# Attention phase: score and output matmuls moved to float32r high/low pairs, with PSUM unloading split between ScalarE and VectorE

A Trainium2 kernel in raw Bass, reviewed for correctness before it was run.

## The reference

~~~python
import numpy as np
import jax
import jax.numpy as jnp
def _softmax(x, axis=-1):
    return jax.nn.softmax(x, axis=axis)
def _gelu(x):
    return jax.nn.gelu(x, approximate=True)
def _silu(x):
    return jax.nn.silu(x)
def _sigmoid(x):
    return jax.nn.sigmoid(x)
def _layernorm(x, axis=-1, eps=1e-05):
    m = jnp.mean(x, axis=axis, keepdims=True)
    v = jnp.var(x, axis=axis, keepdims=True)
    return (x - m) / jnp.sqrt(v + eps)
def _scatter_add(tgt, idx, src, axis=0):
    return tgt.at[idx].add(src)
def _segment_sum(src, seg, n):
    return jax.ops.segment_sum(src, seg, n)
kernel_name = 'mk_xattn_ffn_d1_seqx_r4_cf1e5e'
def setup_inputs(seed: int=0):
    np.random.seed(seed)
    _w = jnp.asarray
    def _rec_inputs():
        import jax
        import jax.numpy as jnp
        _rk = jax.random.key(seed)
        x = -0.0002928 + 1 * jax.random.normal(jax.random.fold_in(_rk, 1), (16, 512, 256), jnp.float32)
        _lenS = 512 - jax.random.randint(jax.random.fold_in(_rk, 7), (16,), 0, max(1, 512 // 4) + 1, jnp.int32)
        _lenS2 = 64 - jax.random.randint(jax.random.fold_in(_rk, 8), (16,), 0, max(1, 64 // 4) + 1, jnp.int32)
        _ctx_1024P = jax.random.normal(jax.random.fold_in(_rk, 11), (16, 16, 256), jnp.float32)
        _ctx_1024c = jax.random.dirichlet(jax.random.fold_in(_rk, 511), 0.3 * jnp.ones((16,), jnp.float32), (16, 64))
        _ctx_1024t = jnp.einsum('bsk,bkd->bsd', _ctx_1024c, _ctx_1024P)
        _ctx_1024t = _ctx_1024t * jax.lax.rsqrt(jnp.mean(jnp.square(_ctx_1024t)) + 1e-12) * 0.953939
        ctx_1024 = -1.39393e-06 + 0.999914 * (_ctx_1024t + 0.3 * jax.random.normal(jax.random.fold_in(_rk, 611), (16, 64, 256), jnp.float32))
        return (x, ctx_1024)
    x, ctx_1024 = _rec_inputs()
    def _L0_xattn_setup():
        import jax, jax.numpy as jnp
        import numpy as np
        B, N, D_MODEL, H, DH = (2, 512, 256, 16, 64)
        SCALE = DH ** (-0.5)
        key = jax.random.key(seed)
        ks = jax.random.split(key, 6)
        def lin(k, fan_in, shape):
            return jax.random.normal(k, shape, dtype=jnp.float32) / np.sqrt(fan_in)
        return {'x': jax.random.normal(ks[0], (B, N, D_MODEL), dtype=jnp.float32), 'context': jax.random.normal(ks[1], (B, N, D_MODEL), dtype=jnp.float32), 'Wq': lin(ks[2], D_MODEL, (D_MODEL, H * DH)), 'Wk': lin(ks[3], D_MODEL, (D_MODEL, H * DH)), 'Wv': lin(ks[4], D_MODEL, (D_MODEL, H * DH)), 'Wo': lin(ks[5], H * DH, (H * DH, D_MODEL)), 'bo': jnp.zeros((D_MODEL,), dtype=jnp.float32)}
    _L0_xattn_all = _L0_xattn_setup()
    _L0_xattn_in = {k: v for k, v in _L0_xattn_all.items() if k in ('Wq', 'Wk', 'Wv', 'Wo', 'bo')}
    del _L0_xattn_all
    def _L0_ffn_setup():
        import jax, jax.numpy as jnp
        import numpy as np
        from jax import lax
        DIM = 256
        INTER = 128
        N_EXPERTS = 16
        TOPK = 4
        ROUTE_SCALE = 2.5
        VOCAB = 8000
        def _silu_and_mul(gu):
            gate, up = jnp.split(gu, 2, axis=-1)
            return jax.nn.silu(gate) * up
        key = jax.random.key(seed)
        ks = jax.random.split(key, 8)
        x = jax.random.normal(ks[0], (2, 128, DIM), dtype=jnp.float32)
        input_ids = jax.random.randint(ks[1], (2, 128), 0, VOCAB)
        s = 0.02
        gate_w = jax.random.normal(ks[2], (N_EXPERTS, DIM), dtype=jnp.float32) * s
        gate_b = jax.random.normal(ks[3], (N_EXPERTS,), dtype=jnp.float32) * s
        w13 = jax.random.normal(ks[4], (N_EXPERTS, 2 * INTER, DIM), dtype=jnp.float32) * s
        w2 = jax.random.normal(ks[5], (N_EXPERTS, DIM, INTER), dtype=jnp.float32) * s
        w13_s = jax.random.normal(ks[6], (2 * INTER, DIM), dtype=jnp.float32) * s
        w2_s = jax.random.normal(ks[7], (DIM, INTER), dtype=jnp.float32) * s
        return {'x': x, 'input_ids': input_ids, 'gate_w': gate_w, 'gate_b': gate_b, 'w13': w13, 'w2': w2, 'w13_s': w13_s, 'w2_s': w2_s}
    _L0_ffn_all = _L0_ffn_setup()
    _L0_ffn_in = {k: v for k, v in _L0_ffn_all.items() if k in ('input_ids', 'gate_w', 'gate_b', 'w13', 'w2', 'w13_s', 'w2_s')}
    del _L0_ffn_all
    return {'x': x, 'ctx_1024': ctx_1024, 'L0_xattn_Wq': _L0_xattn_in['Wq'], 'L0_xattn_Wk': _L0_xattn_in['Wk'], 'L0_xattn_Wv': _L0_xattn_in['Wv'], 'L0_xattn_Wo': _L0_xattn_in['Wo'], 'L0_xattn_bo': _L0_xattn_in['bo'], 'L0_ffn_input_ids': _L0_ffn_in['input_ids'], 'L0_ffn_gate_w': _L0_ffn_in['gate_w'], 'L0_ffn_gate_b': _L0_ffn_in['gate_b'], 'L0_ffn_w13': _L0_ffn_in['w13'], 'L0_ffn_w2': _L0_ffn_in['w2'], 'L0_ffn_w13_s': _L0_ffn_in['w13_s'], 'L0_ffn_w2_s': _L0_ffn_in['w2_s']}
def reference(x, ctx_1024, L0_xattn_Wq, L0_xattn_Wk, L0_xattn_Wv, L0_xattn_Wo, L0_xattn_bo, L0_ffn_input_ids, L0_ffn_gate_w, L0_ffn_gate_b, L0_ffn_w13, L0_ffn_w2, L0_ffn_w13_s, L0_ffn_w2_s):
    import jax
    import jax.numpy as jnp
    def _L0_xattn_ref(x, context, Wq, Wk, Wv, Wo, bo):
        import jax, jax.numpy as jnp
        import numpy as np
        B, N, D_MODEL, H, DH = (2, 512, 256, 16, 64)
        SCALE = DH ** (-0.5)
        b, n, _ = x.shape
        m = context.shape[1]
        q = (x @ Wq).reshape(b, n, H, DH)
        k = (context @ Wk * SCALE).reshape(b, m, H, DH)
        v = (context @ Wv).reshape(b, m, H, DH)
        scores = jnp.einsum('bihd,bjhd->bhij', q, k)
        attn = jax.nn.softmax(scores, axis=-1)
        out = jnp.einsum('bhij,bjhd->bihd', attn, v)
        out = out.reshape(b, n, H * DH)
        return out @ Wo + bo
    def _L0_ffn_ref(x, input_ids, gate_w, gate_b, w13, w2, w13_s, w2_s):
        import jax, jax.numpy as jnp
        import numpy as np
        from jax import lax
        DIM = 256
        INTER = 128
        N_EXPERTS = 16
        TOPK = 4
        ROUTE_SCALE = 2.5
        VOCAB = 8000
        def _silu_and_mul(gu):
            gate, up = jnp.split(gu, 2, axis=-1)
            return jax.nn.silu(gate) * up
        B, S, D = x.shape
        xt = x.reshape(-1, D)
        T = xt.shape[0]
        scores = jax.nn.sigmoid(xt.astype(jnp.float32) @ gate_w.T)
        biased = scores + gate_b
        _, idx = lax.top_k(biased, TOPK)
        w = jnp.take_along_axis(scores, idx, axis=-1)
        w = w / jnp.sum(w, axis=-1, keepdims=True)
        w = w * ROUTE_SCALE
        comb = jnp.zeros((T, N_EXPERTS), jnp.float32)
        comb = comb.at[jnp.arange(T)[:, None], idx].add(w)
        comb = comb.astype(x.dtype)
        def expert_body(y, args):
            w13_e, w2_e, c_e = args
            h = _silu_and_mul(xt @ w13_e.T)
            return (y + c_e[:, None] * (h @ w2_e.T), None)
        y, _ = lax.scan(expert_body, jnp.zeros_like(xt), (w13, w2, comb.T))
        y = y + _silu_and_mul(xt @ w13_s.T) @ w2_s.T
        return y.astype(x.dtype).reshape(B, S, D)
    x = x + _L0_xattn_ref(_layernorm(x, axis=-1), ctx_1024, L0_xattn_Wq, L0_xattn_Wk, L0_xattn_Wv, L0_xattn_Wo, L0_xattn_bo)
    x = x + _L0_ffn_ref(_layernorm(x, axis=-1), L0_ffn_input_ids, L0_ffn_gate_w, L0_ffn_gate_b, L0_ffn_w13, L0_ffn_w2, L0_ffn_w13_s, L0_ffn_w2_s)
    return x
_drawn_inputs = setup_inputs
def setup_inputs(seed=0):
    import zlib
    import numpy as np
    out = dict(_drawn_inputs(seed))
    spreads = {'L0_xattn_bo': (0.0, 0.1)}
    factors = {'L0_ffn_gate_w': 5.138,
     'L0_ffn_gate_b': 8.0,
     'L0_ffn_w13': 4.356,
     'L0_ffn_w2': 4.349,
     'L0_ffn_w13_s': 5.461,
     'L0_ffn_w2_s': 5.46}
    for name, (base, spread) in spreads.items():
        noise = np.random.default_rng([zlib.crc32(name.encode()), seed]).standard_normal(out[name].shape)
        drawn = base * np.exp(spread * noise) if base else spread * noise
        out[name] = jnp.asarray(drawn.astype(out[name].dtype))
    for name, factor in factors.items():
        out[name] = (out[name] * factor).astype(out[name].dtype)
    return out
~~~

## The kernel before

This version passed the check below.

Parts that the change does not touch are left out, as marked.

~~~python
from contextlib import ExitStack
import concourse.bass as bass
from concourse import mybir
F32 = mybir.dt.float32
F32R = mybir.dt.float32r
I32 = mybir.dt.int32
U32 = mybir.dt.uint32
ALU = mybir.AluOpType
ACT = mybir.ActivationFunctionType
AX = mybir.AxisListType
P = 128
B, N, D = 16, 512, 256
H, DH = 16, 64
C = 64
KD = D // P
PAIRS = H // 2
HC = H * C
TILES = B * N // P
TPB = N // P
E, I, TOPK = 16, 128, 4
EA = E + 1
SCALE = DH ** -0.5
ROUTE_SCALE = 2.5
TOK = B * N
STEP = 2 * P
ROOM = TOK + STEP
ROW = D + 1 + EA
ID, CW = D, D + 1
E_BODY = 8
STEPS = (TOK * TOPK + E * (STEP - 1)) // STEP + TOK // STEP
STEPS += -STEPS % E_BODY
SUMS = TOK + STEP
EPS = 1e-5
BODY = 2 * TPB
DRAIN = 6
TURNS = TILES // BODY
NEVER = 3.0e38
def build(nc, x, ctxT, wq, wk, wv, wo, bo, gateT, gate_b, w13, w2, w13_s, w2_s, sums):
    x_t = x.rearrange("b (t p) d -> (b t) p d", p=P)
    scratch = {
        "k": nc.dram_tensor("keys_scratch", [B, P, PAIRS, C], F32).ap(),
        "v": nc.dram_tensor("values_scratch", [B, P, PAIRS, C], F32).ap(),
        "queue": nc.dram_tensor("queue_scratch", [EA * ROOM + STEP, ROW], F32).ap(),
        "table": nc.dram_tensor("table_scratch", [3, 2 * P], I32).ap(),
        "ends": nc.dram_tensor("ends_scratch", [EA, 1], I32).ap(),
    }
    with ExitStack() as outer:
        ident = outer.enter_context(nc.sbuf_tensor("ident", [P, P], F32))
        ones = outer.enter_context(nc.sbuf_tensor("ones", [P, P], F32))
        counts = outer.enter_context(nc.sbuf_tensor("counts", [P, EA], F32))
# ... lines 51 to 64 left out
QUARTER = [["T0", "T1", "G0"], ["G1", "G2", "G3"], ["U0", "U1"], ["U2", "U3"]]
PREP_ORDER = ["T0", "T1", "G0", "G1", "G2", "G3", "U0", "U1", "U2", "U3"]
def side_jobs(m):
    names = ["PL"] if m % 2 == 0 and 0 <= m - 6 < TILES else []
    names += [name for name, lag in (("RT", 2), ("XT", 1)) if 0 <= m - lag < TILES]
    names += QUARTER[m % TPB] if m + TPB - m % TPB < TILES else []
    return names + (["O"] if m < TILES else [])
def jobs_before(m):
    return len(PREP_ORDER) + sum(len(side_jobs(w)) for w in range(m))
TOK_PER_TURN = BODY * P
PER_TURN = jobs_before(3 * BODY) - jobs_before(2 * BODY)
class Job:
    def __init__(self, turn, at):
        self.count, self.before, self.bank = turn * PER_TURN + (at + 1), turn * (PER_TURN // 2) + at // 2, at % 2
        self.first = isinstance(turn, int) and turn == 0 and at < 2
def side_job(i, u, name):
    if isinstance(i, int):
        m = i * BODY + u
        return Job(0, jobs_before(m) + side_jobs(m).index(name))
    m = 2 * BODY + u
    return Job(i, jobs_before(m) + side_jobs(m).index(name) - 2 * PER_TURN)
def prep_job(i, u, name):
    if isinstance(i, int) and i * BODY + u < TPB:
        return Job(0, PREP_ORDER.index(name))
    quarter = [name in q for q in QUARTER].index(True)
    return side_job(i, u // TPB * TPB - TPB + quarter, name)
def valid(i, u, d):
    return 0 <= i * BODY + u + d < TILES if isinstance(i, int) else True
def prepares(i, u):
    return not isinstance(i, int) or i * BODY + u + TPB - u % TPB < TILES
def after_first(i, u):
    return not isinstance(i, int) or i * BODY + u >= 1
def phase_a(nc, ctx, x_t, ctxT, wq, wk, wv, wo, bo, gateT, gate_b, ident, ones, counts, scratch, sums):
    k_d, v_d, queue_d = (scratch[k] for k in ("k", "v", "queue"))
    x1_d = sums[0:TOK].rearrange("(n p) d -> n p d", p=P)
    shared_d = queue_d[0:TOK].rearrange("(n p) d -> n p d", p=P)
    def sb(name, shape, dt=F32):
        return ctx.enter_context(nc.sbuf_tensor(name, shape, dt))
    def sem(name):
        return ctx.enter_context(nc.semaphore(name))
    bo_b = sb("bo_b", [P, D])
    gb_b = sb("gb_b", [P, 2, E])
    gate = sb("gate", [P, KD, E])
    minus_half = sb("minus_half", [P, 2])
    eps = sb("eps", [P, 2])
    waited_pool = sb("waited_pool", [P, 1])
    waited = sb("waited", [P, 2, 1])
    wqT = sb("wqT", [P, PAIRS, D])
    wo_s = sb("wo_s", [P, PAIRS, D])
    wk_s = sb("wk_s", [P, KD, H * DH])
    wv_s = sb("wv_s", [P, KD, H * DH])
    ctx_s = sb("ctx_s", [P, KD, B * C])
    kv_stage = sb("kv_stage", [P, 4, N])
    xin = sb("xin", [P, 4, D])
    xres = sb("xres", [P, 2, D])
    xn = sb("xn", [P, 2, TPB, D])
    xnT = sb("xnT", [P, 2, KD, N])
    kbd = sb("kbd", [P, 2, PAIRS, P])
    vbd = sb("vbd", [P, 2, PAIRS, P])
    G = sb("G", [P, 2, KD, HC])
    U = sb("U", [P, 2, PAIRS, D])
    probs = sb("probs", [P, 2, HC])
    probsT = sb("probsT", [P, 2, PAIRS, P])
    x1 = sb("x1", [P, 2, D])
    rows = sb("rows", [P, BODY, ROW])
    zeros = sb("zeros", [P, STEP // P, D])
    xn2T = sb("xn2T", [P, 2, KD, P])
    rowmax = sb("rowmax", [P, 2, H])
    rowneg = sb("rowneg", [P, 2, H])
    rowsum = sb("rowsum", [P, 2, H])
    rowinv = sb("rowinv", [P, 2, H])
    bn = sb("bn", [P, 2, 2, 6])
    mv = sb("mv", [P, 2, 2, 2])
    veps = sb("veps", [P, 2, 2])
    rstd = sb("rstd", [P, 2, 2])
# ... lines 140 to 158 left out
    S = ctx.enter_context(nc.psum_tensor("S", [P, 2, HC], F32))
    PT = ctx.enter_context(nc.psum_tensor("PT", [P, PAIRS, P], F32))
    side = ctx.enter_context(nc.psum_tensor("side", [P, 2, N], F32))
# ... lines 162 to 191 left out
    maxima_ready = sem("maxima_ready")
    exp_done = sem("exp_done")
    inv_ready = sem("inv_ready")
    probs_ready = sem("probs_ready")
    residual_ready = sem("residual_ready")
    scored = sem("scored")
    biased_ready = sem("biased_ready")
    top_ready = sem("top_ready")
    picked_ready = sem("picked_ready")
    weight_ready = sem("weight_ready")
    wsum_ready = sem("wsum_ready")
    PT_full = sem("PT_full")
    probsT_ready = sem("probsT_ready")
    side_full = sem("side_full")
    side_read = [sem("side_read0"), sem("side_read1")]
    routed = sem("routed")
    CONSTS = 16 * (4 + 2)
    block = ctx.enter_context(nc.Block())
    def unloaded(eng, job):
        eng.wait_ge(side_read[job.bank], job.before + 1)
    def bank_free(eng, job):
        if not job.first:
            eng.wait_ge(side_read[job.bank], job.before)
    @block.sync
    def _(sp):
        for to, of in (wk_s, wk), (wv_s, wv):
            sp.dma_start(to[:], of.rearrange("(k p) n -> p k n", p=P)).then_inc(wkv_in, 16)
        sp.dma_start(ctx_s[:], ctxT.rearrange("(k p) n -> p k n", p=P)).then_inc(wkv_in, 16)
        for m in range(4):
# ... lines 221 to 227 left out
        for m in range(4, 8):
            sp.wait_ge(xn_ready, m - 3)
            sp.dma_start(xin[:, m % 4], x_t[m]).then_inc(xin_in[m % 4], 16)
        for j in range(4 * PAIRS):
            to, pair, half = (k_d, v_d)[j // (2 * PAIRS)], j // 2 % PAIRS, j % 2
            sp.wait_ge(proj_read, j + 1)
            sp.dma_start(to[half * 8:half * 8 + 8, :, pair, :].rearrange("b p c -> p b c"),
                         kv_stage[:, j % 4].rearrange("p (b c) -> p b c", c=C)).then_inc(kv_stored[j % 4], 16)
        for s in range(4):
            sp.wait_ge(kv_stored[s], 16 * PAIRS)
        def load_kv(b, s):
            for h in range(2):
                rows = slice(h * DH, h * DH + DH)
                sp.dma_start(kbd[rows, s, :, h * C:h * C + C], k_d[b, rows]).then_inc(kv_in[s], 16)
                sp.dma_start(vbd[rows, s, :, h * C:h * C + C], v_d[b, rows]).then_inc(kv_in[s], 16)
# ... lines 243 to 246 left out
        def step(i, u):
            n = i * BODY + u
            if u % TPB == 0 and valid(i, u, 2 * TPB):
                b = i * 2 + u // TPB
                sp.wait_ge(side_full, prep_job(i, u, "U3").count)
                load_kv(b + 2, u // TPB)
            if valid(i, u, 8):
                sp.wait_ge(xn_ready, n + 5)
                sp.dma_start(xin[:, u % 4], x_t[n + 8]).then_inc(xin_in[u % 4], 16)
            if valid(i, u, 1):
                if after_first(i, u):
                    unloaded(sp, side_job(i, u - 1, "O"))
                sp.dma_start(xres[:, (u + 1) % 2], x_t[n + 1]).then_inc(xres_in[(u + 1) % 2], 16)
            if valid(i, u, -2):
                unloaded(sp, side_job(i, u - 2, "O"))
                sp.dma_start(x1_d[n - 2], x1[:, u % 2]).then_inc(x1_stored[u % 2], 16)
            if valid(i, u, -7):
# ... lines 264 to 275 left out
    def _(pe):
        pe.wait_ge(wkv_in, 48)
        for j in range(4 * PAIRS):
            w, pair, half = (wk_s, wv_s)[j // (2 * PAIRS)], j // 2 % PAIRS, j % 2
            if j >= 4:
                pe.wait_ge(proj_read, j - 3)
            for k in range(KD):
                mm = pe.matmul(S[:, j // 2 % 2, j % 2 * N:j % 2 * N + N], w[:, k, pair * P:pair * P + P],
                               ctx_s[:, k, half * N:half * N + N], start=(k == 0), stop=(k == KD - 1))
            mm.then_inc(proj_full, 1)
        pe.wait_ge(proj_read, 4 * PAIRS)
        pe.wait_ge(consts_in, CONSTS)
        pe.wait_ge(consts_set, 1)
        def prepare(name, s, job, tiles, loads):
            j, o = int(name[1]), side[:, job.bank]
            bank_free(pe, job)
            if name[0] == "T":
                pe.wait_ge(xn_ready, tiles)
                for t in range(TPB):
                    mm = pe.transpose(o[:, t * P:t * P + P], xn[:, s, t, j * P:j * P + P], ident[:])
            elif name[0] == "G":
                k, half = j // 2, j % 2
                pe.wait_ge(kv_in[s], loads)
                for q in range(PAIRS // 2):
                    pair = half * (PAIRS // 2) + q
                    mm = pe.matmul(o[:, q * P:q * P + P], wqT[:, pair, k * P:k * P + P], kbd[:, s, pair, :],
                                   start=True, stop=True)
            else:
                pe.wait_ge(kv_in[s], loads)
                for q in range(2):
                    mm = pe.matmul(o[:, q * D:q * D + D], vbd[:, s, 2 * j + q, :], wo_s[:, 2 * j + q, :],
                                   start=True, stop=True)
            mm.then_inc(side_full, 1)
        def scores(u):
            s, t = u // TPB % 2, u % TPB
            for half in range(2):
                for k in range(KD):
                    mm = pe.matmul(S[:, u % 2, half * N:half * N + N], xnT[:, s, k, t * P:t * P + P],
                                   G[:, s, k, half * N:half * N + N], start=(k == 0), stop=(k == KD - 1))
            mm.then_inc(S_full, 1)
        for name in PREP_ORDER:
            prepare(name, 0, prep_job(0, 0, name), TPB, 64)
        unloaded(pe, prep_job(0, 0, "U2"))
        unloaded(pe, prep_job(0, 0, "U3"))
        scores(0)
        scores(1)
        def step(i, u):
            n = i * BODY + u
            if valid(i, u, 0):
                pe.wait_ge(probs_ready, n + 1)
                if after_first(i, u):
                    pe.wait_ge(probsT_ready, n * 2)
                for pair in range(PAIRS):
                    mm = pe.transpose(PT[:, pair, :], probs[:, u % 2, pair * P:pair * P + P], ident[:])
                    if pair % 4 == 3:
                        mm.then_inc(PT_full, 1)
            if valid(i, u, 2):
                pe.wait_ge(exp_done, n + 1)
                if (u + 2) % TPB == 0:
                    unloaded(pe, prep_job(i, u + 2, "G3"))
                scores(u + 2)
            if u % 2 == 0 and valid(i, u, -6):
                job = side_job(i, u, "PL")
                bank_free(pe, job)
                s = (u - 6) // 2 % 2
                pe.wait_ge(before_step, i * BODY + (u - 4))
                o = side[:, job.bank, 0:2 * E]
                pe.matmul(o, earlier[:], picked[:, s].rearrange("p t e -> p (t e)"), start=True, stop=False)
                pe.matmul(o, ones[:], before[:, s].rearrange("p t e -> p (t e)"), start=False, stop=True)\
                    .then_inc(side_full, 1)
            if valid(i, u, -2):
                job = side_job(i, u, "RT")
                bank_free(pe, job)
                unloaded(pe, side_job(i, u - 1, "XT"))
                for k in range(KD):
                    mm = pe.matmul(side[:, job.bank, 0:E], xn2T[:, u % 2, k, :], gate[:, k, :],
                                   start=(k == 0), stop=(k == KD - 1))
                mm.then_inc(side_full, 1)
            if valid(i, u, -1):
                job = side_job(i, u, "XT")
                bank_free(pe, job)
                pe.wait_ge(xn2_ready, n)
                for k in range(KD):
                    mm = pe.transpose(side[:, job.bank, k * P:k * P + P], rows[:, (u - 1) % BODY, k * P:k * P + P], ident[:])
                mm.then_inc(side_full, 1)
            if prepares(i, u):
                q = u // TPB + 1
                for name in QUARTER[u % TPB]:
                    prepare(name, q % 2, side_job(i, u, name), i * BODY + (TPB * q + TPB), i * 64 + (64 * (q // 2) + 64))
            if valid(i, u, 0):
                job = side_job(i, u, "O")
                bank_free(pe, job)
                pe.wait_ge(probsT_ready, n * 2 + 2)
                for pair in range(PAIRS):
                    mm = pe.matmul(side[:, job.bank, 0:D], probsT[:, u % 2, pair, :], U[:, u // TPB % 2, pair, :],
                                   start=(pair == 0), stop=(pair == PAIRS - 1))
                mm.then_inc(side_full, 1)
        turns(pe, BODY, TURNS, DRAIN, step)
    @block.scalar
    def _(act):
        SPLITS = (9, 12, 16, 16)
        for j in range(4 * PAIRS):
            act.wait_ge(proj_full, j + 1)
            if j >= 4:
                act.wait_ge(kv_stored[j % 4], 16 * (j // 4))
            act.mul(kv_stage[:, j % 4], S[:, j // 2 % 2, j % 2 * N:j % 2 * N + N],
                    SCALE if j < 2 * PAIRS else 1.0).then_inc(proj_read, 1)
        def unload(name, s, job):
            j, o = int(name[1]), side[:, job.bank]
            act.wait_ge(side_full, job.count)
            if name[0] == "T":
                act.copy(xnT[:, s, j, :], o).then_inc(side_read[job.bank], 1)
            elif name[0] == "G":
                k, half = j // 2, j % 2
                act.copy(G[:, s, k, half * N:half * N + N], o).then_inc(side_read[job.bank], 1)
            else:
                act.copy(U[:, s, 2 * j:2 * j + 2, :], o.rearrange("p (q d) -> p q d", q=2))\
                   .then_inc(side_read[job.bank], 1)
        def exponentials(u, tiles, heads):
            act.wait_ge(maxima_ready, tiles)
            for h in heads:
                last = act.activation(probs[:, u % 2, h * C:h * C + C], S[:, u % 2, h * C:h * C + C], ACT.Exp,
                                      bias=rowneg[:, u % 2, h:h + 1], accum_out=rowsum[:, u % 2, h:h + 1])
            if heads[-1] == H - 1:
                last.then_inc(exp_done, 1)
        for name in PREP_ORDER:
            unload(name, 0, prep_job(0, 0, name))
        exponentials(0, 1, range(H))
        def step(i, u):
            n = i * BODY + u
            if valid(i, u, 0):
                for half in range(2):
                    act.wait_ge(PT_full, n * 2 + (half + 1))
                    pairs = slice(half * PAIRS // 2, (half + 1) * PAIRS // 2)
                    act.copy(probsT[:, u % 2, pairs], PT[:, pairs]).then_inc(probsT_ready, 1)
            if valid(i, u, 1):
                exponentials(u + 1, n + 2, range(0, SPLITS[0]))
            if valid(i, u, -2):
                job = side_job(i, u, "RT")
                act.wait_ge(side_full, job.count)
                act.activation(explog[:, (u - 2) // 2 % 2, u % 2], side[:, job.bank, 0:E], ACT.Exp, scale=-1.0)\
                   .then_inc(side_read[job.bank], 1)
            if valid(i, u, -1):
                job = side_job(i, u, "XT")
                act.wait_ge(side_full, job.count)
                act.copy(xn2T[:, (u - 1) % 2], side[:, job.bank, 0:D].rearrange("p (k t) -> p k t", k=KD))\
                   .then_inc(side_read[job.bank], 1)
            names = QUARTER[u % TPB] if prepares(i, u) else []
            for j in range(3):
                if valid(i, u, 1) and SPLITS[j] < SPLITS[j + 1]:
                    exponentials(u + 1, n + 2, range(SPLITS[j], SPLITS[j + 1]))
                if j < len(names):
                    unload(names[j], (u // TPB + 1) % 2, side_job(i, u, names[j]))
        turns(act, BODY, TURNS, DRAIN, step)
    @block.gpsimd
    def _(pool):
        def pool_wait(signal, value):
            pool.wait_ge(signal, value)
            pool.tensor_tensor(waited_pool[:], eps[:, 0:1], eps[:, 0:1], ALU.add)
        pool.memset(kbd[:], 0.0)
        pool.memset(vbd[:], 0.0).then_inc(bd_zero, 1)
        pool.memset(minus_half[:], -0.5)
        pool.memset(eps[:], EPS)
        pool.memset(ones[:], 1.0)
        pool.memset(before[:, 1], 0.0)
# ... lines 441 to 466 left out
        for m in range(8):
            reciprocal_deviation(m % 2, slice(1, 2), m + 1)
        pool.wait_ge(consts_in, CONSTS)
        residual(0, 16)
        def step(i, u):
            n = i * BODY + u
            norms = slice(0 if valid(i, u, -1) else 1, 2 if valid(i, u, 8) else 1)
            if norms.start < norms.stop:
                reciprocal_deviation(u % 2, norms, n + 9)
            if u % 2 and valid(i, u, -5):
                s = (u - 5) // 2 % 2
                pool.wait_ge(routed, i * (BODY // 2) + (u - 3) // 2)
                if valid(i, u, -9):
                    unloaded(pool, side_job(i, u - 3, "PL"))
                pool.tensor_tensor(before[:, s, 0], before[:, 1 - s, 1], picked[:, 1 - s, 1], ALU.add).then_inc(before_step, 1)
                pool.wait_ge(before_step, i * BODY + (u - 4))
# ... lines 483 to 501 left out
    def _(dve):
        def wait_on_copy(sem, value, of):
            dve.wait_ge(sem, value)
            dve.tensor_copy(waited[:, 0:of.shape[1]], of)
        def first_stats(u, loads):
            dve.wait_ge(xin_in[u % 4], loads)
            return dve.bn_stats(bn[:, u % 2, 1], xin[:, u % 4])
        def normalise(to, of, slot, norm):
            return dve.tensor_scalar(to, of, mv[:, slot, norm, 0:1], rstd[:, slot, norm:norm + 1], ALU.subtract, ALU.mult)
        def maxima(u, tiles):
            dve.wait_ge(S_full, tiles)
            dve.tensor_reduce(rowmax[:, u % 2], S[:, u % 2].rearrange("p (h c) -> p h c", c=C), AX.X, ALU.max).then_inc(max_ready, 1)
            dve.wait_ge(max_ready, tiles)
            dve.tensor_scalar(rowneg[:, u % 2], rowmax[:, u % 2], -1.0, None, ALU.mult).then_inc(maxima_ready, 1)
        def divide(u, tiles):
            p = probs[:, u % 2].rearrange("p (h c) -> p h c", c=C)
            dve.wait_ge(exp_done, tiles)
            dve.reciprocal(rowinv[:, u % 2], rowsum[:, u % 2]).then_inc(inv_ready, 1)
            dve.wait_ge(inv_ready, tiles)
            dve.tensor_tensor(p, p, rowinv[:, u % 2].unsqueeze(2).to_broadcast([P, H, C]), ALU.mult)\
               .then_inc(probs_ready, 1)
        for m in range(8):
            first_stats(m, 16 * (m // 4 + 1)).then_inc(bn_done, 1)
            dve.wait_ge(bn_done, m + 1)
            dve.bn_aggr(mv[:, m % 2, 1], bn[:, m % 2, 1]).then_inc(stats_ready, 1)
            dve.wait_ge(rstd_ready, m + 1)
            normalise(xn[:, m // TPB, m % TPB], xin[:, m % 4], m % 2, 1).then_inc(xn_ready, 1)
        dve.wait_ge(consts_in, CONSTS)
        maxima(0, 1)
        maxima(1, 2)
        divide(0, 1)
        def route(i, u, c):
            s = (u - 4) // 2 % 2
            unloaded(dve, side_job(i, u - 1, "RT"))
            dve.tensor_scalar(denom[:], explog[:, s], 1.0, None, ALU.add).then_inc(scored, 1)
            dve.wait_ge(scored, c * 2 + 1)
            dve.reciprocal(score[:], denom[:]).then_inc(scored, 1)
            dve.wait_ge(scored, c * 2 + 2)
            dve.tensor_tensor(biased[:], score[:], gb_b[:], ALU.add).then_inc(biased_ready, 1)
            wait_on_copy(biased_ready, c + 1, biased[:, 0:1, 0:1])
# ... lines 542 to 563 left out
        def queue_slots(i, u, c):
            s = (u - 6) // 2 % 2
            job = side_job(i, u, "PL")
            dve.wait_ge(side_full, job.count)
            dve.tensor_tensor(place[:], side[:, job.bank, 0:2 * E].rearrange("p (t e) -> p t e", t=2), first_row[:],
                              ALU.add).then_inc(side_read[job.bank], 1)
            unloaded(dve, job)
            dve.tensor_tensor(placed[:], place[:], picked[:, s], ALU.mult).then_inc(place_step, 1)
# ... lines 572 to 581 left out
        def step(i, u):
            n = i * BODY + u
            second, first = valid(i, u, -1), valid(i, u, 8)
            norms = slice(0 if second else 1, 2 if first else 1)
            if second:
                job = side_job(i, u - 1, "O")
                s = (u - 1) % 2
                dve.wait_ge(side_full, job.count)
                dve.wait_ge(residual_ready, n)
                if valid(i, u, -3):
                    dve.wait_ge(x1_stored[s], i * (8 * BODY) + 16 * ((u - 1) // 2))
                dve.tensor_tensor(x1[:, s], side[:, job.bank, 0:D], xres[:, s], ALU.add).then_inc(side_read[job.bank], 1)
                unloaded(dve, job)
                last = dve.bn_stats(bn[:, u % 2, 0], x1[:, s])
            if first:
                last = first_stats(u, i * 32 + 16 * (u // 4 + 3))
            if second or first:
                last.then_inc(bn_done, 1)
                wait_on_copy(bn_done, n + 9, bn[:, u % 2, norms, 0:1])
                if second:
                    last = dve.bn_aggr(mv[:, u % 2, 0], bn[:, u % 2, 0])
                if first:
                    last = dve.bn_aggr(mv[:, u % 2, 1], bn[:, u % 2, 1])
                last.then_inc(stats_ready, 1)
            if u % 2 == 0 and valid(i, u, -6):
                queue_slots(i, u, i * (BODY // 2) + (u - 6) // 2)
            if second or first:
                dve.wait_ge(rstd_ready, n + 9)
            if second:
                if valid(i, u, -9):
                    dve.wait_ge(queued[(u - 1) % BODY], i * (16 * TOPK) + 16 * TOPK * ((u - 9) // BODY + 1))
                    dve.wait_ge(shared_queued[(u - 1) % BODY], i * 16 + 16 * ((u - 9) // BODY + 1))
                normalise(rows[:, (u - 1) % BODY, 0:D], x1[:, (u - 1) % 2], u % 2, 0).then_inc(xn2_ready, 1)
            if first:
                normalise(xn[:, u // TPB % 2, u % TPB], xin[:, u % 4], u % 2, 1).then_inc(xn_ready, 1)
            if u % 2 == 0 and valid(i, u, -4):
                route(i, u, i * (BODY // 2) + (u - 4) // 2)
            if valid(i, u, 2):
                maxima(u + 2, n + 3)
            if valid(i, u, 1):
                divide(u + 1, n + 2)
        turns(dve, BODY, TURNS, DRAIN, step)
E_TURNS = STEPS // E_BODY
SHARED = TOK // STEP // E_BODY
PER_SHARED = E // SHARED
def e_turns(eng, drain, step):
    for u in range(E_BODY):
        step(0, u, True)
    with eng.Fori(1, SHARED) as i:
        for u in range(E_BODY):
            step(i, u, True)
    with eng.Fori(SHARED, E_TURNS - 1) as i:
# ... lines 634 to 639 left out
HALVES = STEP // P
def phase_e(nc, ctx, w13, w2, w13_s, w2_s, ident, ones, counts, scratch, out_sums):
    queue_d, table_d, ends_d = (scratch[k] for k in ("queue", "table", "ends"))
    CHUNKS = 2
    def sb(name, shape, dt=F32):
        return ctx.enter_context(nc.sbuf_tensor(name, shape, dt))
    def sem(name):
        return ctx.enter_context(nc.semaphore(name))
    w13_hl = sb("w13_hl", [P, EA, KD, 2, 2 * I], F32R)
    w2_hl = sb("w2_hl", [P, EA, 2, D], F32R)
    stage = sb("stage", [P, 2, 3, D])
    steps_t = sb("steps_t", [1, 6 * P], I32)
    X = sb("X", [P, E_BODY, HALVES, ROW])
    xT_hl = sb("xT_hl", [P, 2, 2, KD, STEP], F32R)
    gated = sb("gated", [P, 2, HALVES, I])
    hid = sb("hid", [P, 2, HALVES, I])
# ... lines 656 to 683 left out
    XT = ctx.enter_context(nc.psum_tensor("XT", [P, 2, KD, STEP], F32))
    UP = ctx.enter_context(nc.psum_tensor("UP", [P, 2, HALVES, 2 * I], F32))
    HT = ctx.enter_context(nc.psum_tensor("HT", [P, 2, 2 * STEP], F32))
    Y = ctx.enter_context(nc.psum_tensor("Y", [P, 2, HALVES, D], F32))
    N_PS, CUM = HT[0:EA, 1, STEP:STEP + P], HT[:, 1, STEP + P:STEP + P + 2 * EA]
# ... lines 689 to 720 left out
    def ok(i, u, d):
        return 0 <= i * E_BODY + u + d < STEPS if isinstance(i, int) else True
    def loads(i, u):
        return i * 16 + 16 * (u // E_BODY + 1)
    def adds(i, u):
        return i * (16 * E_BODY) + 32 * (u // 2 + 1)
    def first_row(i, u):
        m = i * E_BODY + u
        return steps_t[0:1, bass.ds(m, 1)]
    def expert(i, u):
        m = i * E_BODY + (2 * P + u)
        return steps_t[0:1, bass.ds(m, 1)]
    def order(i, u):
        m = i * E_BODY + (4 * P + u)
        return steps_t[0:1, bass.ds(m, 1)]
    def staged(i, u):
        q = u * PER_SHARED // E_BODY + 1
        return i * PER_SHARED + q, q % 2, i * (16 * PER_SHARED) + 32 * (q // 2 + 1)
    def splits(u):
        return u * PER_SHARED % E_BODY == 0
    @block.sync
    def _(sp):
        def load_weights(s, a, b):
            sp.dma_start(stage[:, s, 0:KD], a).then_inc(stage_in[s], 16)
            sp.dma_start(stage[:, s, KD], b).then_inc(stage_in[s], 16)
        def load_rows(i, u, row):
            if ok(i, u, -E_BODY):
# ... lines 748 to 750 left out
        def step(i, u, shared):
            if shared:
                load_rows(i, u, i * (E_BODY * STEP) + u * STEP)
                if splits(u):
# ... lines 755 to 758 left out
                    load_weights(s, a, b)
            else:
                load_rows(i, u, sp.value_load(first_row(i, u), min_val=0, max_val=EA * ROOM))
        def w13_q(q):
            return w13[:, bass.ds(q - 1, 1)].rearrange("(k p) a n -> p k (a n)", p=P)
        def w2_q(q):
            return w2[:, bass.ds(q - 1, 1)].rearrange("p a n -> p (a n)")
        load_weights(0, w13_s.rearrange("(k p) n -> p k n", p=P), w2_s)
        for u in range(E_BODY):
# ... lines 768 to 794 left out
    def _(pe):
# ... lines 796 to 800 left out
        def transposes(i, u):
# ... lines 802 to 804 left out
            pe.wait_ge(rows_in[u % E_BODY], loads(i, u))
            for k in range(KD):
                for t in range(HALVES):
                    mm = pe.transpose(XT[:, u % 2, k, t * P:t * P + P], X[:, u % E_BODY, t, k * P:k * P + P], ident[:])
            mm.then_inc(xt_full, 1)
        transposes(0, 0)
        transposes(0, 1)
        def step(i, u, shared):
# ... lines 813 to 816 left out
            if ok(i, u, 0):
                e = 0 if shared else pe.value_load(expert(i, u), min_val=0, max_val=EA - 1)
                if ok(i, u, -2):
                    pe.wait_ge(hid_ready, m - 1)
                pe.wait_ge(x_low, m + 1)
                passes = [(xh, wh, k) for xh, wh in ((0, 0), (0, 1), (1, 0)) for k in range(KD)]
                for t in range(HALVES):
                    for xh, wh, k in passes:
                        mm = pe.matmul(UP[:, u % 2, t], xT_hl[:, u % 2, xh, k, t * P:t * P + P],
                                       w13_hl[:, bass.ds(e, 1), k, wh, :].rearrange("p a n -> p (a n)"),
                                       start=((xh, wh, k) == passes[0]), stop=((xh, wh, k) == passes[-1]))
                mm.then_inc(up_full, 1)
            if ok(i, u, 2):
                transposes(i, u + 2)
            if ok(i, u, -1):
# ... lines 832 to 834 left out
                for t in range(HALVES):
                    mm = pe.transpose(HT[:, (u - 1) % 2, t * P:t * P + P], hid[:, (u - 1) % 2, t], ident[:])
                mm.then_inc(ht_full, 1)
            if ok(i, u, -2):
                e = 0 if shared else pe.value_load(expert(i, u - 2), min_val=0, max_val=EA - 1)
                if ok(i, u, -4):
                    pe.wait_ge(y_ready, m - 3)
                pe.wait_ge(ht_low, m - 1)
                for t in range(HALVES):
                    for hh, wh in ((0, 0), (0, 1), (1, 0)):
                        mm = pe.matmul(Y[:, u % 2, t], hidT_hl[:, u % 2, hh, t * P:t * P + P],
                                       w2_hl[:, bass.ds(e, 1), wh, :].rearrange("p a d -> p (a d)"),
                                       start=(hh + wh == 0), stop=(hh == 1))
                mm.then_inc(y_full, 1)
        e_turns(pe, 3, step)
    @block.scalar
    def _(act):
        def high_weights(q, s, loads):
            act.wait_ge(stage_in[s], loads)
            act.copy(w13_hl[:, bass.ds(q, 1), :, 0], stage[:, s:s + 1, 0:KD]).then_inc(w_high, 1)
            act.copy(w2_hl[:, bass.ds(q, 1), 0], stage[:, s:s + 1, KD]).then_inc(w_high, 1)
        high_weights(0, 0, 32)
        def x_highs(i, u):
            m = i * E_BODY + u
            act.wait_ge(xt_full, m + 1)
            if ok(i, u, -2):
                act.wait_ge(up_full, m - 1)
            act.copy(xT_hl[:, u % 2, 0], XT[:, u % 2]).then_inc(x_high, 1)
        x_highs(0, 0)
        x_highs(0, 1)
        def step(i, u, shared):
# ... lines 866 to 873 left out
            if ok(i, u, -1):
                act.wait_ge(ht_full, m)
                if ok(i, u, -3):
                    act.wait_ge(y_full, m - 2)
                act.copy(hidT_hl[:, (u - 1) % 2, 0], HT[:, (u - 1) % 2, 0:STEP]).then_inc(ht_high, 1)
            if ok(i, u, -2):
                act.wait_ge(y_full, m - 1)
                if ok(i, u, -6):
                    act.wait_ge(added[u % 2], adds(i, u - 6))
                act.copy(y[:, (u - 2) % 4], Y[:, u % 2]).then_inc(y_ready, 1)
            if shared and splits(u):
                high_weights(*staged(i, u))
        e_turns(act, 3, step)
    @block.vector
    def _(dve):
# ... lines 889 to 910 left out
        dve.tensor_scalar(offset[:], sums[:, 0], float(ROOM), None, ALU.mult)
        then(dve.tensor_tensor(within[:], number[:], sums[:, 1], ALU.subtract))
        then(dve.scalar_tensor_tensor(out=masked[:], in0=within[:], scalar=float(STEP), in1=used[:], op0=ALU.mult, op1=ALU.mult))
        then(dve.tensor_scalar(opening[:], masked[:], 0.0, None, ALU.is_equal))
        dve.scalar_tensor_tensor(out=table[:, 2], in0=opening[:], scalar=32.0, in1=waits[:], op0=ALU.mult, op1=ALU.add)
        dve.tensor_tensor(table[:, 0], masked[:], offset[:], ALU.add)
        dve.tensor_scalar(table[:, 1], sums[:, 0], float(EA - 1), None, ALU.min).then_inc(table_ready, 1)
        def low_weights(q, s, highs):
            dve.wait_ge(w_high, highs)
            dve.tensor_tensor(w13_hl[:, bass.ds(q, 1), :, 1], stage[:, s:s + 1, 0:KD], w13_hl[:, bass.ds(q, 1), :, 0].bitcast(F32),
                              ALU.subtract).then_inc(w_low, 1)
            dve.tensor_tensor(w2_hl[:, bass.ds(q, 1), 1], stage[:, s:s + 1, KD], w2_hl[:, bass.ds(q, 1), 0].bitcast(F32),
                              ALU.subtract).then_inc(w_low, 1)
        low_weights(0, 0, 2)
        def x_lows(i, u):
            m = i * E_BODY + u
            dve.wait_ge(x_high, m + 1)
            dve.tensor_tensor(xT_hl[:, u % 2, 1], XT[:, u % 2], xT_hl[:, u % 2, 0].bitcast(F32), ALU.subtract).then_inc(x_low, 1)
        x_lows(0, 0)
        x_lows(0, 1)
        def step(i, u, shared):
# ... lines 932 to 946 left out
            if ok(i, u, -1):
                dve.wait_ge(ht_high, m)
                dve.tensor_tensor(hidT_hl[:, (u - 1) % 2, 1], HT[:, (u - 1) % 2, 0:STEP],
                                  hidT_hl[:, (u - 1) % 2, 0].bitcast(F32), ALU.subtract).then_inc(ht_low, 1)
            if shared and splits(u):
                q, s, _ = staged(i, u)
# ... lines 953 to 993 left out
def kernel(**inputs):
# ... lines 995 to 1015 left out
    for name, value in arrays.items():
        value = np.ascontiguousarray(value)
        feeds[f"in_{name}"] = value
        args[name] = nc.dram_tensor(f"in_{name}", value.shape, mybir.dt.from_np(value.dtype), kind="ExternalInput").ap()
    args["sums"] = nc.dram_tensor("out_y", (SUMS, D), F32, kind="ExternalOutput").ap()
# ... lines 1021 to 1024 left out
~~~

## The change

The attention phase ran its score and output products as plain fp32 matmuls. This version splits each of the four operands (normalised x, G, U and the transposed probabilities) into a float32r high part and a float32r residual, and forms each product from three float32r passes: high·high, high·low and low·high. ScalarE copies the high part out of PSUM, then VectorE subtracts it from the same PSUM data to write the low part and releases the bank. This is the scheme the expert phase already uses, so accuracy should stay close to fp32 at a lower TensorE cost.

~~~diff
--- before.py
+++ after.py
@@ -87,8 +87,12 @@
     if isinstance(i, int) and i * BODY + u < TPB:
         return Job(0, PREP_ORDER.index(name))
     quarter = [name in q for q in QUARTER].index(True)
     return side_job(i, u // TPB * TPB - TPB + quarter, name)
+def prep_count(i, u, name):
+    order = [x for q in QUARTER for x in q]
+    return i * (len(order) * BODY // TPB) + (len(order) * (u // TPB + 1) + order.index(name) + 1)
+PASSES = ((0, 0), (0, 1), (1, 0))
 def valid(i, u, d):
     return 0 <= i * BODY + u + d < TILES if isinstance(i, int) else True
 def prepares(i, u):
     return not isinstance(i, int) or i * BODY + u + TPB - u % TPB < TILES
@@ -117,15 +121,15 @@
     kv_stage = sb("kv_stage", [P, 4, N])
     xin = sb("xin", [P, 4, D])
     xres = sb("xres", [P, 2, D])
     xn = sb("xn", [P, 2, TPB, D])
-    xnT = sb("xnT", [P, 2, KD, N])
+    xnT_hl = sb("xnT_hl", [P, 2, 2, KD, N], F32R)
     kbd = sb("kbd", [P, 2, PAIRS, P])
     vbd = sb("vbd", [P, 2, PAIRS, P])
-    G = sb("G", [P, 2, KD, HC])
-    U = sb("U", [P, 2, PAIRS, D])
+    G_hl = sb("G_hl", [P, 2, 2, KD, HC], F32R)
+    U_hl = sb("U_hl", [P, 2, 2, PAIRS, D], F32R)
     probs = sb("probs", [P, 2, HC])
-    probsT = sb("probsT", [P, 2, PAIRS, P])
+    probsT_hl = sb("probsT_hl", [P, 2, 2, PAIRS, P], F32R)
     x1 = sb("x1", [P, 2, D])
     rows = sb("rows", [P, BODY, ROW])
     zeros = sb("zeros", [P, STEP // P, D])
     xn2T = sb("xn2T", [P, 2, KD, P])
@@ -200,9 +204,11 @@
     picked_ready = sem("picked_ready")
     weight_ready = sem("weight_ready")
     wsum_ready = sem("wsum_ready")
     PT_full = sem("PT_full")
-    probsT_ready = sem("probsT_ready")
+    probsT_high = sem("probsT_high")
+    probsT_low = sem("probsT_low")
+    prep_high = sem("prep_high")
     side_full = sem("side_full")
     side_read = [sem("side_read0"), sem("side_read1")]
     routed = sem("routed")
     CONSTS = 16 * (4 + 2)
@@ -308,11 +314,13 @@
             mm.then_inc(side_full, 1)
         def scores(u):
             s, t = u // TPB % 2, u % TPB
             for half in range(2):
-                for k in range(KD):
-                    mm = pe.matmul(S[:, u % 2, half * N:half * N + N], xnT[:, s, k, t * P:t * P + P],
-                                   G[:, s, k, half * N:half * N + N], start=(k == 0), stop=(k == KD - 1))
+                passes = [(xh, gh, k) for xh, gh in PASSES for k in range(KD)]
+                for xh, gh, k in passes:
+                    mm = pe.matmul(S[:, u % 2, half * N:half * N + N], xnT_hl[:, s, xh, k, t * P:t * P + P],
+                                   G_hl[:, s, gh, k, half * N:half * N + N],
+                                   start=((xh, gh, k) == passes[0]), stop=((xh, gh, k) == passes[-1]))
             mm.then_inc(S_full, 1)
         for name in PREP_ORDER:
             prepare(name, 0, prep_job(0, 0, name), TPB, 64)
         unloaded(pe, prep_job(0, 0, "U2"))
@@ -323,9 +331,9 @@
             n = i * BODY + u
             if valid(i, u, 0):
                 pe.wait_ge(probs_ready, n + 1)
                 if after_first(i, u):
-                    pe.wait_ge(probsT_ready, n * 2)
+                    pe.wait_ge(probsT_low, n * 2)
                 for pair in range(PAIRS):
                     mm = pe.transpose(PT[:, pair, :], probs[:, u % 2, pair * P:pair * P + P], ident[:])
                     if pair % 4 == 3:
                         mm.then_inc(PT_full, 1)
@@ -364,14 +372,22 @@
                     prepare(name, q % 2, side_job(i, u, name), i * BODY + (TPB * q + TPB), i * 64 + (64 * (q // 2) + 64))
             if valid(i, u, 0):
                 job = side_job(i, u, "O")
                 bank_free(pe, job)
-                pe.wait_ge(probsT_ready, n * 2 + 2)
-                for pair in range(PAIRS):
-                    mm = pe.matmul(side[:, job.bank, 0:D], probsT[:, u % 2, pair, :], U[:, u // TPB % 2, pair, :],
-                                   start=(pair == 0), stop=(pair == PAIRS - 1))
+                pe.wait_ge(probsT_low, n * 2 + 2)
+                passes = [(ph, uh, pair) for ph, uh in PASSES for pair in range(PAIRS)]
+                for ph, uh, pair in passes:
+                    mm = pe.matmul(side[:, job.bank, 0:D], probsT_hl[:, u % 2, ph, pair, :], U_hl[:, u // TPB % 2, uh, pair, :],
+                                   start=((ph, uh, pair) == passes[0]), stop=((ph, uh, pair) == passes[-1]))
                 mm.then_inc(side_full, 1)
         turns(pe, BODY, TURNS, DRAIN, step)
+    def prep_views(name, s, job, half):
+        j, o = int(name[1]), side[:, job.bank]
+        if name[0] == "T":
+            return xnT_hl[:, s, half, j, :], o
+        if name[0] == "G":
+            return G_hl[:, s, half, j // 2, j % 2 * N:j % 2 * N + N], o
+        return U_hl[:, s, half, 2 * j:2 * j + 2, :], o.rearrange("p (q d) -> p q d", q=2)
     @block.scalar
     def _(act):
         SPLITS = (9, 12, 16, 16)
         for j in range(4 * PAIRS):
@@ -379,36 +395,29 @@
             if j >= 4:
                 act.wait_ge(kv_stored[j % 4], 16 * (j // 4))
             act.mul(kv_stage[:, j % 4], S[:, j // 2 % 2, j % 2 * N:j % 2 * N + N],
                     SCALE if j < 2 * PAIRS else 1.0).then_inc(proj_read, 1)
-        def unload(name, s, job):
-            j, o = int(name[1]), side[:, job.bank]
+        def unload_high(name, s, job):
+            to, of = prep_views(name, s, job, 0)
             act.wait_ge(side_full, job.count)
-            if name[0] == "T":
-                act.copy(xnT[:, s, j, :], o).then_inc(side_read[job.bank], 1)
-            elif name[0] == "G":
-                k, half = j // 2, j % 2
-                act.copy(G[:, s, k, half * N:half * N + N], o).then_inc(side_read[job.bank], 1)
-            else:
-                act.copy(U[:, s, 2 * j:2 * j + 2, :], o.rearrange("p (q d) -> p q d", q=2))\
-                   .then_inc(side_read[job.bank], 1)
+            act.copy(to, of).then_inc(prep_high, 1)
         def exponentials(u, tiles, heads):
             act.wait_ge(maxima_ready, tiles)
             for h in heads:
                 last = act.activation(probs[:, u % 2, h * C:h * C + C], S[:, u % 2, h * C:h * C + C], ACT.Exp,
                                       bias=rowneg[:, u % 2, h:h + 1], accum_out=rowsum[:, u % 2, h:h + 1])
             if heads[-1] == H - 1:
                 last.then_inc(exp_done, 1)
         for name in PREP_ORDER:
-            unload(name, 0, prep_job(0, 0, name))
+            unload_high(name, 0, prep_job(0, 0, name))
         exponentials(0, 1, range(H))
         def step(i, u):
             n = i * BODY + u
             if valid(i, u, 0):
                 for half in range(2):
                     act.wait_ge(PT_full, n * 2 + (half + 1))
                     pairs = slice(half * PAIRS // 2, (half + 1) * PAIRS // 2)
-                    act.copy(probsT[:, u % 2, pairs], PT[:, pairs]).then_inc(probsT_ready, 1)
+                    act.copy(probsT_hl[:, u % 2, 0, pairs], PT[:, pairs]).then_inc(probsT_high, 1)
             if valid(i, u, 1):
                 exponentials(u + 1, n + 2, range(0, SPLITS[0]))
             if valid(i, u, -2):
                 job = side_job(i, u, "RT")
@@ -424,9 +433,9 @@
             for j in range(3):
                 if valid(i, u, 1) and SPLITS[j] < SPLITS[j + 1]:
                     exponentials(u + 1, n + 2, range(SPLITS[j], SPLITS[j + 1]))
                 if j < len(names):
-                    unload(names[j], (u // TPB + 1) % 2, side_job(i, u, names[j]))
+                    unload_high(names[j], (u // TPB + 1) % 2, side_job(i, u, names[j]))
         turns(act, BODY, TURNS, DRAIN, step)
     @block.gpsimd
     def _(pool):
         def pool_wait(signal, value):
@@ -519,14 +528,21 @@
             dve.reciprocal(rowinv[:, u % 2], rowsum[:, u % 2]).then_inc(inv_ready, 1)
             dve.wait_ge(inv_ready, tiles)
             dve.tensor_tensor(p, p, rowinv[:, u % 2].unsqueeze(2).to_broadcast([P, H, C]), ALU.mult)\
                .then_inc(probs_ready, 1)
+        def unload_low(name, s, job, highs):
+            to, of = prep_views(name, s, job, 1)
+            high, _ = prep_views(name, s, job, 0)
+            dve.wait_ge(prep_high, highs)
+            dve.tensor_tensor(to, of, high.bitcast(F32), ALU.subtract).then_inc(side_read[job.bank], 1)
         for m in range(8):
             first_stats(m, 16 * (m // 4 + 1)).then_inc(bn_done, 1)
             dve.wait_ge(bn_done, m + 1)
             dve.bn_aggr(mv[:, m % 2, 1], bn[:, m % 2, 1]).then_inc(stats_ready, 1)
             dve.wait_ge(rstd_ready, m + 1)
             normalise(xn[:, m // TPB, m % TPB], xin[:, m % 4], m % 2, 1).then_inc(xn_ready, 1)
+        for at, name in enumerate(PREP_ORDER):
+            unload_low(name, 0, prep_job(0, 0, name), at + 1)
         dve.wait_ge(consts_in, CONSTS)
         maxima(0, 1)
         maxima(1, 2)
         divide(0, 1)
@@ -602,8 +618,14 @@
                     last = dve.bn_aggr(mv[:, u % 2, 0], bn[:, u % 2, 0])
                 if first:
                     last = dve.bn_aggr(mv[:, u % 2, 1], bn[:, u % 2, 1])
                 last.then_inc(stats_ready, 1)
+            if valid(i, u, 0):
+                for half in range(2):
+                    pairs = slice(half * PAIRS // 2, (half + 1) * PAIRS // 2)
+                    dve.wait_ge(probsT_high, n * 2 + (half + 1))
+                    dve.tensor_tensor(probsT_hl[:, u % 2, 1, pairs], PT[:, pairs], probsT_hl[:, u % 2, 0, pairs].bitcast(F32),
+                                      ALU.subtract).then_inc(probsT_low, 1)
             if u % 2 == 0 and valid(i, u, -6):
                 queue_slots(i, u, i * (BODY // 2) + (u - 6) // 2)
             if second or first:
                 dve.wait_ge(rstd_ready, n + 9)
@@ -613,12 +635,19 @@
                     dve.wait_ge(shared_queued[(u - 1) % BODY], i * 16 + 16 * ((u - 9) // BODY + 1))
                 normalise(rows[:, (u - 1) % BODY, 0:D], x1[:, (u - 1) % 2], u % 2, 0).then_inc(xn2_ready, 1)
             if first:
                 normalise(xn[:, u // TPB % 2, u % TPB], xin[:, u % 4], u % 2, 1).then_inc(xn_ready, 1)
+            names = QUARTER[u % TPB] if prepares(i, u) else []
+            def lows(jobs):
+                for name in jobs:
+                    unload_low(name, (u // TPB + 1) % 2, side_job(i, u, name), prep_count(i, u, name))
+            lows(names[:1])
             if u % 2 == 0 and valid(i, u, -4):
                 route(i, u, i * (BODY // 2) + (u - 4) // 2)
+            lows(names[1:2])
             if valid(i, u, 2):
                 maxima(u + 2, n + 3)
+            lows(names[2:])
             if valid(i, u, 1):
                 divide(u + 1, n + 2)
         turns(dve, BODY, TURNS, DRAIN, step)
 E_TURNS = STEPS // E_BODY
~~~

## The check

The check is the build for the chip, then a run in the instruction-level simulator with its race detector on. The run must end, and the outputs must be finite and agree with the reference within bounds. The ways it can end:

A. it passes
B. a data race: two accesses to the same memory (SBUF, PSUM or DRAM) that nothing orders, a PSUM bank conflict among them
C. a semaphore race: a wait that different increments can meet, or an increment or clear that is not ordered with a wait and can change what the wait sees
D. deadlock or hang: instructions wait on each other for ever, whether the build finds the cycle, the simulator stops, or the run times out
E. NaN or inf turns up in an output or on the way
F. wrong values: finite, but they differ from the reference by more than the check allows
G. a read of memory that was never written or still holds another tile's data, or an access out of bounds
H. the build refuses the kernel: no space, an operand or instruction that the hardware rules do not allow, or a check of the builder such as low-precision accumulation
I. the chip stops the program with an error

## The review, before the run

**Release of `side` banks.** For prepare jobs, ACT now signals `prep_high`, and DVE's `unload_low` signals `side_read[job.bank]`. DVE does not wait on `side_full` itself. ACT did, before its copy, so `dve.wait_ge(prep_high, highs)` also orders the PE write before the DVE read. PE refills a bank only after `bank_free`, so ACT and DVE never read it while PE writes. Increments of one `side_read` come from two engines, but each follows the previous one through PE, so no wait can be met early.

**Counts.** ACT raises `prep_high` 10 times in the prologue and 10 per batch. `prep_count` gives `i*20 + 10*(u//4+1) + index + 1`. At i=0, u=0, T0 this is 11; at u=5, G1 it is 24. Both match ACT's order. `probsT_high` and `probsT_low` each rise by two per tile, against waits of `n*2 + (half+1)`, `n*2` and `n*2 + 2`. Jobs per turn are 4+8+8+20+8 = 48, so bank parity holds across turns.

**Deadlock.** An even window's job order on PE is PL, RT, XT, n0, n1, n2, O.
- DVE's step reads O(u-1), then probsT lows, PL, row normalise, n0, route, n1, `maxima`, n2, `divide`.
- The probsT lows need PT(u), which PE issues first in its step, after DVE's previous `divide` and lows.
- XT needs `xn2_ready` and PL's bank, both from DVE before n0. n0 needs RT's bank and n1 needs XT's, both freed by ACT.
- n2 needs the low of n0. O needs the low of n1 when there are three names, or of n0 when there are two. DVE reaches both without waiting for O(u).
- ACT's exponentials for u+1 need maxima from DVE's previous step.
- Window 0 and the prologue close the same way. DVE finishes eight xn tiles before the first low, and only G0 onward waits for it.

**Operands before use.** Scores for a new batch wait on G3. Earlier lows precede it on DVE, and each implies its ACT high. O waits on `probsT_low`; DVE issued the U lows in earlier steps, and bank waits on later jobs cover U2 and U3 too.

**Reuse.** The slot for batch q was last read by PE for batch q-2, before the new prepare jobs in PE order. ACT's next write of `probsT_hl[:, u % 2]` follows `PT_full`, which follows O(u-2) and the older lows. The DVE read of `high` finishes before PE can trigger ACT's overwrite.

**PSUM.** PT halves are four pairs × 128 × 4 B = one bank, so DVE on half 0 and ACT on half 1 use different banks. PE rewrites PT only after both lows. Total PSUM is unchanged at eight banks. Each subtraction has one PSUM and one SBUF input.

**Accumulation.** Each score half opens on `passes[0]` and closes on the last of six matmuls; O does so over 24. Each group stays in one bank.

**Shapes and dtypes.** `prep_views` keeps the old T, G and U indexing with a high/low dimension inserted, and the matmul slices agree. Copy to F32R, then subtraction with `.bitcast(F32)`, is the expert phase's accepted pattern. N=512 fp32 output fits one bank.

**SBUF.** The enlarged tensors add 8192 + 32768 + 8192 = 49152 B. The visible allocations come to about 204.4 KB. The Trainium skill's SBUF page puts usable space near 208 KiB, 212992 B, leaving about 8.6 KB for the omitted routing tensors. Those named in the code are mostly 64 to 512 B each, so this should fit.

**Numerics.** The dropped low·low term should be near fp32 rounding. Gate logits remain fp32. A near-tie in top-4 could still flip for some token, as could happen before.

The place that deserves least trust is SBUF capacity, followed by top-k sensitivity to the changed rounding.

Chances: A 85%, B 3%, C 1%, D 2%, E 1%, F 4%, G 1%, H 3%, I 0%.

Forecast: A

## The result

The version passed the check.

## Why

The change holds because every hand-over that moved from ScalarE to VectorE kept a full chain of waits. All slips below are not run.

**`side` banks.** Three engines now share each prepare job. ACT waits on `act.wait_ge(side_full, job.count)`, copies and raises `prep_high`. DVE waits on `dve.wait_ge(prep_high, highs)`, subtracts and raises `side_read[job.bank]`. PE refills only after `bank_free`. So ACT and DVE have both read a bank before PE writes it again, and they never read it together. Had ACT's copy kept its `side_read` increment, PE could have overwritten the bank under DVE's read.

**Counts.** The prologue raises `prep_high` 10 times, and each of the 15 later batches raises it 10 more, which makes 160. The last wait, for "U3" at i = 7, u = 3, is 140 + 10·(0 + 1) + 9 + 1 = 160. `QUARTER` flattened equals `PREP_ORDER`, so the index agrees with ACT's order. Leaving out the 10 for the prologue would have let DVE subtract before the matching copy.

**`PT` and `probsT_hl`.** PE rewrites `PT` only after `pe.wait_ge(probsT_low, n * 2)`. That implies both of DVE's reads of the previous tile, and through `probsT_high` both of ACT's. O's wait in the previous window, `probsT_low` at `n * 2 + 2` with n one smaller, already asks for the same value, so this wait repeats a cover that PE's own order gives. Each half of `PT` is 4·128·4 B = 2 KiB, one bank, so DVE on one half and ACT on the other do not meet. O waits on `probsT_low` at `n * 2 + 2`, after both parts are written.

**Place of the lows in DVE's order.** In an even window PE issues PL, RT, XT, the prepare jobs, then O. XT needs the bank freed by `queue_slots` and the rows behind `xn2_ready`. DVE does both before `lows(names[:1])`. Were that call above them, DVE would wait there for n0's copy. n0 stands behind XT on PE, and XT would wait for DVE code standing after the call: a cycle. In the prologue, T0 needs four tiles of `xn_ready`, and `scores(0)` waits for "U2" and "U3". The low loop stands after the tile loop and before `maxima(0, 1)`, so neither waits on code behind it.

**Operands of a new batch.** The G3 wait in PE's step names one bank only. It covers all T and G parts because DVE writes the lows in program order, each after ACT's high. Slots are safe too: the last O of batch q-2 is in window 4(q-2)+3, and the first U job for q is in window 4(q-1)+2.

**Numbers.** With a = ah + al and b = bh + bl, up to the rounding of the low parts, which are themselves written as float32r, `PASSES` keeps ah·bh, ah·bl and al·bh, and drops al·bl. `start` and `stop` fall on the first and last pass of each group. The expert phase already used this split in the version that passed. Dropping a cross pass would have left an error of the order of the float32r rounding.

**Space.** PSUM stays at 4 + 2 + 2 = 8 banks. SBUF grows by 49152 B per partition to about 204.4 kB in the allocations shown. That the build accepted it is known; the margin left is not.

The pass also does not settle how far the outputs lay from the bound, whether any top-4 choice flipped, or whether the new version is faster.

## On a chip

The rounding of float32r on silicon, and so the real size of the dropped low·low term and its effect on near-ties in the top-4 choice, stays open; nothing shown gives it. That ACT, DVE and PE avoid one another in `PT` and `side` on a chip rests on the semaphore waits in the code and, for the two halves of `PT` and the two slots of `side`, on their lying in different banks. This matters because the Trainium skill's page "PSUM — Partial Sum Buffer" says colliding accesses are not arbitrated: they raise an error, colliding reads mostly return wrong data, and ScalarE or VectorE writes that collide are mostly dropped.

## The review in hindsight

The forecast was right. Two steps decided it. The first was following each bank through the new three-engine hand-over and seeing that DVE's lack of a `side_full` wait is covered by ACT's, with `prep_high` between them. The second was writing PE's job order beside DVE's step order and checking that each bank a prepare job needs is freed earlier in DVE's program or by ACT.

The count check used two sample values, T0 at 11 and G1 at 24. They were right, but the closing total of 160 at i = 7 would have been the stronger test, because it also covers the last batch prepared.

The deadlock walk wrote out PE's job order for even windows only and gave window 0 and the prologue one bullet. Odd windows have a different start: RT, XT, then names, with XT taking the bank of the previous O. DVE frees that bank at the top of its step, so the conclusion stands, but the step was not written out. The SBUF estimate was honest about the omitted allocations and placed the least trust where the visible code could not decide.

## What to carry to other kernels

When a buffer's release moves from one engine to a second that reads after the first, check that every wait which meant "the first has read" now means "both have read", including waits that guard rewriting the source.
When new waits are put into an engine's program, write the producer's job order beside it and check that, before it reaches the new wait, the engine frees every bank and raises every signal that the jobs up to the awaited one need from it.
Check a new counting formula at its first and its last value against the total number of increments, with prologue increments included.
